# A change to a kernel

A Trainium2 kernel in raw Bass. Each change is traced through the code before it is run; then its result is given, and at the end why.

## The inputs

From the reference program:

~~~python
kernel_name = 'mk_adj_preln_d1_adj_256_28811c'
_drawn_inputs = setup_inputs
def setup_inputs(seed: int = 0):
    np.random.seed(seed)
    _w = jnp.asarray
    def _rec_inputs():
        import jax
        import jax.numpy as jnp
        _gk = jax.random.key(seed)
        x = -0.0005207 + 1.001 * jax.random.normal(jax.random.fold_in(_gk, 1), (8192, 256), jnp.float32)
        _w = (1.0 + jnp.arange(8192, dtype=jnp.float32)) ** -0.5
        _w = _w / _w.mean()
        _pij = jnp.clip(0.000488281 * _w[:, None] * _w[None, :], 0.0, 1.0)
        _a = jax.random.uniform(jax.random.fold_in(_gk, 2), (8192, 8192)) < _pij
        adj = _a.astype(jnp.int32)
        return x, adj
    x, adj = _rec_inputs()
    def _L0_gnn_setup():
        import jax, jax.numpy as jnp
        import numpy as np
        N, IN_DIM, OUT_DIM = (8192, 256, 256)
        NEG_INF = -1000000000.0
        key = jax.random.key(seed)
        k1, k2, k3, k4 = jax.random.split(key, 4)
        X = jax.random.normal(k1, (N, IN_DIM), dtype=jnp.float32)
        A = jax.random.randint(k2, (N, N), 0, 2).astype(jnp.int32)
        W_fc = jax.random.normal(k3, (IN_DIM, OUT_DIM), dtype=jnp.float32) * (1.0 / np.sqrt(IN_DIM))
        b_fc = jnp.zeros((OUT_DIM,), dtype=jnp.float32)
        w_att = jax.random.normal(k4, (2 * OUT_DIM,), dtype=jnp.float32) * (1.0 / np.sqrt(2 * OUT_DIM))
        b_att = jnp.zeros((), dtype=jnp.float32)
        return {'X': X, 'A': A, 'W_fc': W_fc, 'b_fc': b_fc, 'w_att': w_att, 'b_att': b_att}
    _L0_gnn_all = _L0_gnn_setup()
    _L0_gnn_in = {k: v for k, v in _L0_gnn_all.items() if k in ('W_fc', 'b_fc', 'w_att', 'b_att', )}
    del _L0_gnn_all
    return {
        "x": x,
        "adj": adj,
        "L0_gnn_W_fc": _L0_gnn_in["W_fc"],
        "L0_gnn_b_fc": _L0_gnn_in["b_fc"],
        "L0_gnn_w_att": _L0_gnn_in["w_att"],
        "L0_gnn_b_att": _L0_gnn_in["b_att"],
    }
def setup_inputs(seed=0):
    import zlib
    import numpy as np
    out = dict(_drawn_inputs(seed))
    spreads = {'L0_gnn_b_fc': (0.0, 0.1)}
    factors = {}
    for name, (base, spread) in spreads.items():
        noise = np.random.default_rng([zlib.crc32(name.encode()), seed]).standard_normal(out[name].shape)
        drawn = base * np.exp(spread * noise) if base else spread * noise
        out[name] = jnp.asarray(drawn.astype(out[name].dtype))
    for name, factor in factors.items():
        out[name] = (out[name] * factor).astype(out[name].dtype)
    return out
~~~

## The kernel

This version passes the check below. Parts that the changes do not touch are left out, as marked.

~~~python
from contextlib import ExitStack
import concourse.bass as bass
from concourse import mybir
ALU = mybir.AluOpType
ACT = mybir.ActivationFunctionType
AX = mybir.AxisListType
F32, F16, I32 = mybir.dt.float32, mybir.dt.float16, mybir.dt.int32
F8, BF16 = mybir.dt.float8e4, mybir.dt.bfloat16
P = 128
N = 8192
D = 256
NT = N // P
KH = D // P
LN_EPS = 1e-5
NV = D + 1
NE = D + 2
PITCH = 264
HIGH = PITCH
GT = 4
NG = NT // GT
DC = GT // 2
Q = 4
QP = P // Q
F = P // QP
CW = N // Q
PACK = 4
CWORDS = CW // PACK
PAIRS = NT // 2
QUARTER_ORDER = (0, 2, 1, 3)
RAW_TILES = 4
RAW = RAW_TILES * F
AHEAD = 6
RING = 4
UNROLL = 8
FIRST_ROWS = 3
JOIN = 8
STATS_AHEAD = {2: (3,), 3: (4,), 4: (5,), 5: (6, 7), 6: (8,), 7: (9, 10), 8: (11, 12), 9: (13,), 10: (14,), 11: (15,)}
EARLY_STEPS = {9: 3, 10: 1, 11: 2, 12: 3, 13: 3, 14: 3, 15: 5}
LAST_STEPS = 3
LAST_PIECE = 12
PIECES = [(0, 1), (1, 2), (2, 4)] + [(t, t + 4) for t in range(4, NT - LAST_PIECE, 4)] + [(NT - LAST_PIECE, NT)]
SHIFT = 8
TOP = 32768.0
TINY = 1e-20
RSTD_STEPS = 5
EPI_STEPS = 7
NEG_INF = -1e9
MAX_SPREAD = 6.0
MAX_DEPTH = 1e8
MIN_G, MAX_G = 1e-12, 1e15
GEN_STEPS = 7
def build(nc, x, adj, w_fc, b_fc, w_att, b_att, scratch, out):
    with ExitStack() as ctx:
        def sb(name, shape, dt=F32):
            return ctx.enter_context(nc.sbuf_tensor(name, shape, dt))
        def sem(name):
            return ctx.enter_context(nc.semaphore(name))
# ... lines 58 to 64 left out
        y_sums = sb("y_sums", [P, KH, NG])
# ... lines 66 to 69 left out
        y_t = sb("y_t", [P, 2, KH, GT * P])
        w_ext = sb("w_ext", [P, KH, NE])
# ... lines 72 to 74 left out
        ident = sb("ident", [P, P])
        ones_n = sb("ones_n", [P, P])
# ... lines 77 to 79 left out
        g_bound = sb("g_bound", [P, 1])
        inv_bound = sb("inv_bound", [P, 1])
        e_scale = sb("e_scale", [P, 1])
        extremes = sb("extremes", [P, 3])
        least = sb("least", [P, 2])
        max_row = sb("max_row", [3, 1])
        max_diag = sb("max_diag", [3, 3])
        shift_terms = sb("shift_terms", [P, 3])
        row_shift = sb("row_shift", [P, 1])
        checks = sb("checks", [P, 4])
        direct = sb("direct", [P, 1], I32)
        neg_m = sb("neg_m", [P, 1])
        s_dst = sb("s_dst", [P, NT])
# ... lines 93 to 99 left out
        g_ext = g_mem[:, SHIFT:]
        slots = g_mem[:].rearrange("p t c -> p (t c)").bitcast(F16).rearrange("p (t c) -> p t c", c=2 * PITCH)
        low, high = slots[:, :, 0:D], slots[:, :, HIGH:HIGH + D]
        high_e = slots[:, :, HIGH:HIGH + D + 2]
        e_high, e_low = slots[:, 0:NT, HIGH + D], slots[:, 0:NT, HIGH + D + 1]
        words = mask[:].rearrange("p f c -> p (f c)").bitcast(I32).rearrange("p (f a t) -> p f t a", f=F, a=QP)
        at = turned[:].rearrange("p h t f b -> p (h t f b)").bitcast(F8).rearrange("p (h t m r) -> p h t m r", h=RING, m=P, r=PACK)
# ... lines 107 to 112 left out
        w_prod, w_sq = w_work[:, 0:2], w_work[:, 2]
# ... lines 114 to 120 left out
        acc = ctx.enter_context(nc.psum_tensor("acc", [P, RING, 512], F32))
        turn_acc = ctx.enter_context(nc.psum_tensor("turn_acc", [P, 2, 512], F32))
        side_acc = ctx.enter_context(nc.psum_tensor("side_acc", [P, 2, 512], F32))
        g_acc = acc
        extremes_all = side_acc[:, 0, D:D + 3]
        weights_in = sem("weights_in")
        biases_in = sem("biases_in")
        x_in = [sem(f"x_in_{g}") for g in range(NG)]
# ... lines 129 to 131 left out
        stored = [sem(f"stored_{k}") for k in range(RING)]
        ident_ready = sem("ident_ready")
        consts = sem("consts")
        w_ready = sem("w_ready")
        w_sq_ready = sem("w_sq_ready")
        norms_psum = sem("norms_psum")
        norm_max = sem("norm_max")
# ... lines 139 to 144 left out
        y_dve = sem("y_dve")
        y_act = sem("y_act")
        yt_psum = sem("yt_psum")
        yt_ready = sem("yt_ready")
        g_psum = sem("g_psum")
        g_ready = sem("g_ready")
        y_sum_step = sem("y_sum_step")
        mean_rows_ready = sem("mean_rows_ready")
        g_mean_psum = sem("g_mean_psum")
        g_mean_ready = sem("g_mean_ready")
        extremes_ready = sem("extremes_ready")
        extremes_turned = sem("extremes_turned")
        max_step = sem("max_step")
        extremes_all_ready = sem("extremes_all_ready")
        neg_m_ready = sem("neg_m_ready")
        s_dst_kept = sem("s_dst_kept")
        e_ready = sem("e_ready")
        es_ready = sem("es_ready")
        hi_ready = sem("hi_ready")
        lo_dve = sem("lo_dve")
# ... lines 165 to 169 left out
        shift_step = sem("shift_step")
        check_step = sem("check_step")
# ... lines 172 to 190 left out
        out_rows = out.rearrange("(p t) d -> t p d", t=NT)
        def load_tile(i, slot):
            for q in QUARTER_ORDER:
                nc.gpsimd.dma_start(raw[q * QP:(q + 1) * QP, F * slot:F * (slot + 1)], adj_quarters[i, q]).then_inc(raw_in[slot], 16)
        def wait(eng, s, count):
            if not isinstance(count, int) or count > 0:
                eng.wait_ge(s, count)
        def is_direct(eng):
            eng.wait_ge(check_step, 6)
            return eng.value_load(direct[0:1, 0:1], min_val=0, max_val=1)
        block = ctx.enter_context(nc.Block())
        @block.sync
        def _(sp):
            sp.dma_start(g_ext[:, 0:DC, 0:D], x_groups[0][:, 0:DC]).then_inc(x_first_in, 16)
            for g in range(1, NG):
                sp.dma_start(g_ext[:, GT * g:GT * (g + 1), 0:D], x_groups[g]).then_inc(x_in[g], 16)
            def load_residual(i, slot):
                wait(sp, out_ready, i - RING + 1)
                sp.dma_start(x_res[:, slot], x_tiles[i]).then_inc(x_res_in[slot], 16)
            def store(i, slot):
                sp.wait_ge(out_ready, i + 1)
                sp.dma_start(out_tiles[i], y_out[:, slot]).then_inc(stored[slot], 16)
            def direct_rows():
                for i in range(RING):
                    load_residual(i, i)
                with sp.Fori(0, NT // RING - 1) as w:
                    for n in range(RING):
                        store(RING * w + n, n)
                        load_residual(RING * (w + 1) + n, n)
                for i in range(NT - RING, NT):
                    store(i, i % RING)
                for slot in range(RING):
                    sp.wait_ge(stored[slot], 16 * (NT // RING))
            def general_rows():
                sp.wait_ge(s_dst_kept, 1)
                sp.dma_start(scratch.rearrange("(p t) -> p t", t=NT), s_dst[:]).then_inc(gen_scratch, 16)
                sp.wait_ge(gen_scratch, 16)
                sp.wait_ge(transposed, FIRST_ROWS * F)
                sp.dma_start(gen_s_dst, scratch.partition_broadcast(P)).then_inc(gen_s_dst_in, 16)
                for slot in range(RAW_TILES):
                    sp.wait_ge(raw_in[slot], 16 * Q * (1 + (slot < AHEAD - RAW_TILES)))
                def row_tile(w):
                    wait(sp, gen_step, GEN_STEPS * (w - 1) + 4)
                    sp.dma_start(gen_adj, adj_rows[w]).then_inc(gen_adj_in, 16)
                    wait(sp, gen_out, w)
                    sp.dma_start(x_res[:, 0], x_rows[w]).then_inc(gen_x_in, 16)
                    sp.wait_ge(gen_out, w + 1)
                    sp.dma_start(out_rows[w], y_out[:, 0]).then_inc(gen_stored, 16)
                row_tile(0)
                with sp.Fori(1, NT) as w:
                    row_tile(w)
                sp.wait_ge(gen_stored, 16 * NT)
            with sp.If(is_direct(sp) > 0):
                direct_rows()
            with sp.Else():
                general_rows()
        @block.gpsimd
        def _(pool):
            nc.gpsimd.memset(ident[:], 0.0).then_inc(ident_ready, 1)
            pool.wait_ge(ident_ready, 1)
            nc.gpsimd.affine_select(out=ident[:], in_=ident[:], compare_op=ALU.not_equal, fill=1.0, base=0,
                                    pattern=[[-1, P]], channel_multiplier=1).then_inc(ident_ready, 1)
            pool.wait_ge(x_in[NG - 1], 16)
            for i in range(RAW_TILES):
                load_tile(i, i)
            for i in range(RAW_TILES, AHEAD):
                pool.wait_ge(masked, F * (i - RAW_TILES + 1))
                load_tile(i, i % RAW_TILES)
            def next_tile(i, slot):
                pool.wait_ge(masked, F * (i - RAW_TILES + 1))
                load_tile(i, slot)
            with pool.If(is_direct(pool) > 0):
                for i in range(AHEAD, 2 * RAW_TILES):
                    next_tile(i, i % RAW_TILES)
                with pool.Fori(2, NT // RAW_TILES) as w:
                    for n in range(RAW_TILES):
                        next_tile(RAW_TILES * w + n, n)
        @block.tensor
        def _(pe):
            pe.wait_ge(ident_ready, 2)
            def turn(g, k):
                pe.wait_ge(y_dve, DC * (g + 1))
                pe.wait_ge(y_act, (GT - DC) * (g + 1))
                wait(pe, yt_ready, KH * g)
                for h in range(KH):
                    for n in range(GT):
                        mm = nc.tensor.transpose(turn_acc[:, h, n * P:(n + 1) * P], y[:, k, n, h * P:(h + 1) * P], ident[:])
                    mm.then_inc(yt_psum, 1)
            def times_w(g, k, first=0, end=GT):
                pe.wait_ge(yt_ready, KH * (g + 1))
                for n in range(first, end):
                    wait(pe, g_ready, GT * (g - 1) + n + 1 + (n + 1) % 2)
                    for h in range(KH):
                        mm = nc.tensor.matmul(g_acc[:, n, 0:NE], y_t[:, k, h, n * P:(n + 1) * P], w_ext[:, h],
                                              start=(h == 0), stop=(h == KH - 1))
                    mm.then_inc(g_psum, 1)
            turn(0, 0)
            pe.wait_ge(w_ready, 1)
            for g in range(2):
                times_w(g, g, end=GT // 2)
                turn(g + 1, 1 - g)
                times_w(g, g, first=GT // 2)
            pe.wait_ge(w_sq_ready, 1)
            pe.wait_ge(consts, 2)
            for k in range(KH):
                mm = nc.tensor.matmul(side_acc[:, 0, 0:D], ones_n[:], w_sq[:, k], start=(k == 0), stop=(k == KH - 1))
            mm.then_inc(norms_psum, 1)
            with pe.Fori(1, NG // 2 - 1) as w:
                for k in range(2):
                    turn(2 * w + k + 1, 1 - k)
                    times_w(2 * w + k, k)
            turn(NG - 1, 1)
            times_w(NG - 2, 0)
            times_w(NG - 1, 1)
            pe.wait_ge(extremes_ready, 3)
            nc.tensor.transpose(side_acc[0:3, 0, 0:P], extremes[:], ident[:]).then_inc(extremes_turned, 1)
            pe.wait_ge(max_step, 2)
            nc.tensor.matmul(extremes_all, ones_n[0:3, :], max_diag[:], start=True, stop=True).then_inc(extremes_all_ready, 1)
            pe.wait_ge(mean_rows_ready, KH)
            for h in range(KH):
                mm = nc.tensor.matmul(side_acc[:, 1, 0:D], mean_rows[:, h], w_ext[:, h, 0:D], start=(h == 0), stop=(h == KH - 1))
            mm.then_inc(g_mean_psum, 1)
            def products(bank, slot, t):
                turned_t = at[:, slot, t // PACK, :, t % PACK]
                def low_product():
                    return nc.tensor.matmul(acc[:, bank, 0:D], turned_t, low[:, t], start=False, stop=False)
                def high_product():
                    return nc.tensor.matmul(acc[:, bank, 0:D + 2], turned_t, high_e[:, t], start=(t == 0), stop=(t == NT - 1))
                if t == 0:
                    high_product()
                    return low_product()
                low_product()
                return high_product()
            def direct_products():
                pe.wait_ge(es_ready, 3)
                for first, end in PIECES:
                    pe.wait_ge(lo_dve, end)
                    for row in range(FIRST_ROWS if end >= JOIN else FIRST_ROWS - 1):
                        if first == 0:
                            pe.wait_ge(transposed, F * (row + 1))
                        begin = first
                        if end == JOIN and row == FIRST_ROWS - 1:
                            pe.wait_ge(transposed, F * FIRST_ROWS)
                            begin = 0
                        for t in range(begin, end):
                            mm = products(row, row, t)
                        if end == NT:
                            mm.then_inc(summed, 1)
                def row_tile(i, bank, slot):
                    pe.wait_ge(transposed, F * (i + 1))
                    wait(pe, out_ready, i - RING + 1)
                    pe.nop(nofuse=True)
                    for t in range(NT):
                        mm = products(bank, slot, t)
                    mm.then_inc(summed, 1)
                for i in range(FIRST_ROWS, RING):
                    row_tile(i, i, i)
                with pe.Fori(1, NT // RING) as w:
                    for n in range(RING):
                        row_tile(RING * w + n, n, n)
            def general_products():
                pe.wait_ge(g_ready, NT)
                pe.wait_ge(gen_setup, 2)
                def row_tile(w):
                    pe.wait_ge(gen_exp, w + 1)
                    wait(pe, gen_out, w)
                    for t in range(NT + 1):
                        if t < NT:
                            wait(pe, gen_turn_ready, NT * w + t - 1)
                            nc.tensor.transpose(turn_acc[:, t % 2, 0:P], gen_blocks[:, t], ident[:]).then_inc(gen_turn_psum, 1)
                        if t > 0:
                            pe.wait_ge(gen_turn_ready, NT * w + t)
                            nc.tensor.matmul(acc[:, 0, 0:NV], gen_turned[:, (t - 1) % 2], g_ext[:, t - 1, 0:NV],
                                             start=(t == 1), stop=(t == NT)).then_inc(gen_product, 1)
# ... lines 365 to 371 left out
        @block.scalar
        def _(act):
            act.dma_start(g_ext[:, DC:GT, 0:D], x_groups[0][:, DC:GT]).then_inc(x_in[0], 16)
            act.dma_start(w_ext[:, :, 0:D], w_fc.rearrange("(k p) d -> p k d", p=P)).then_inc(weights_in, 16)
            act.dma_start(wa_b[:], w_att.partition_broadcast(P)).then_inc(weights_in, 16)
            act.dma_start(b_all[:], b_fc.partition_broadcast(P)).then_inc(biases_in, 16)
            act.dma_start(shift_terms[:, 0:1], b_att.partition_broadcast(P)).then_inc(biases_in, 16)
            act.preload_act_table(ACT.Sqrt)
            act.wait_ge(consts, 2)
            def deviation(g):
                act.wait_ge(var_ready, GT * (g + 1))
                nc.scalar.activation(std[:, bass.ds(GT * g, GT)], mean_var[:, bass.ds(g, 1), :, 1], ACT.Sqrt, bias=eps[:, 0:1]).then_inc(std_ready, 1)
            def centre(g, k, n):
                act.wait_ge(rstd_step, RSTD_STEPS * (g + 1))
                wait(act, yt_psum, KH * (g - 1))
                nc.scalar.activation(y[:, k, n], g_ext[:, bass.ds(GT * g + n, 1), 0:D], ACT.Relu,
                                     bias=neg_mean[:, bass.ds(g, 1), n - DC:n - DC + 1], scale=rstd[:, bass.ds(GT * g + n, 1)]).then_inc(y_act, 1)
            def turned_y(g, k):
                for h in range(KH):
                    act.wait_ge(yt_psum, KH * g + h + 1)
                    wait(act, g_psum, GT * (g - 1))
                    nc.scalar.activation(y_t[:, k, h], turn_acc[:, h], ACT.Relu, accum_out=y_sums[:, h, bass.ds(g, 1)]).then_inc(yt_ready, 1)
            def stored_g(g, m):
                act.wait_ge(g_psum, GT * g + 2 * m + 2)
                nc.scalar.activation(g_ext[:, bass.ds(GT * g + 2 * m, 2), 0:NE], g_acc[:, 2 * m:2 * m + 2, 0:NE], ACT.Copy).then_inc(g_ready, 2)
            deviation(0)
            for n in range(DC, GT):
                centre(0, 0, n)
            turned_y(0, 0)
            deviation(1)
            for n in range(DC, GT):
                centre(1, 1, n)
            stored_g(0, 0)
            turned_y(1, 1)
            deviation(2)
            stored_g(0, 1)
            for n in range(DC, GT):
                centre(2, 0, n)
            deviation(3)
            def group(g, k, centred=True, deviated=True):
                turned_y(g + 1, 1 - k)
                if deviated:
                    deviation(g + 3)
                if centred:
                    centre(g + 2, k, 2)
                stored_g(g, 0)
                if centred:
                    centre(g + 2, k, 3)
                stored_g(g, 1)
            group(1, 1)
            with act.Fori(1, 3) as w:
                for k in range(2):
                    group(2 * w + k, k)
            act.wait_ge(norm_max, 1)
            nc.scalar.activation(w_norm[:], w_norm_sq[:], ACT.Sqrt, scale=float(D * N)).then_inc(norm_root, 1)
            with act.Fori(3, NG // 2 - 2) as w:
                for k in range(2):
                    group(2 * w + k, k)
            group(NG - 4, 0)
            group(NG - 3, 1, deviated=False)
            group(NG - 2, 0, centred=False, deviated=False)
            stored_g(NG - 1, 0)
            stored_g(NG - 1, 1)
            act.preload_act_table(ACT.Exp)
            act.wait_ge(neg_m_ready, 1)
            nc.scalar.activation(e[:], g_ext[:, :, D], ACT.Exp, bias=neg_m[:, 0:1]).then_inc(e_ready, 1)
            def high_part(w, n):
                t = UNROLL * w + n
                wait(act, lo_dve, t - SHIFT + 1)
                nc.scalar.activation(high[:, t], g_ext[:, t, 0:D], ACT.Copy, scale=es[:, bass.ds(t, 1)]).then_inc(hi_ready, 1)
            act.wait_ge(es_ready, 1)
            for n in range(SHIFT):
                high_part(0, n)
            def direct_parts():
                with act.Fori(1, NT // UNROLL) as w:
                    for n in range(UNROLL):
                        high_part(w, n)
                act.wait_ge(g_mean_psum, 1)
                nc.scalar.activation(g_mean, side_acc[:, 1, 0:D], ACT.Copy).then_inc(g_mean_ready, 1)
            def general_exponentials():
                def row_tile(w):
                    act.wait_ge(gen_step, GEN_STEPS * w + 6)
                    nc.scalar.activation(gen_scores, gen_scores, ACT.Exp, bias=neg_row_max[:, 0:1]).then_inc(gen_exp, 1)
                    for t in range(NT):
                        act.wait_ge(gen_turn_psum, NT * w + t + 1)
                        wait(act, gen_product, NT * w + t - 1)
                        nc.scalar.activation(gen_turned[:, t % 2], turn_acc[:, t % 2, 0:P], ACT.Copy).then_inc(gen_turn_ready, 1)
                row_tile(0)
                with act.Fori(1, NT) as w:
                    row_tile(w)
# ... lines 462 to 466 left out
        def _(dve):
            nc.vector.memset(ones_n[:], 1.0 / N).then_inc(consts, 1)
            nc.vector.memset(eps[:], LN_EPS).then_inc(consts, 1)
            def statistics(g, n):
                nc.vector.bn_stats(stats[:, n], g_ext[:, GT * g + n, 0:D]).then_inc(stats_done, 1)
            def aggregate(g, n):
                nc.vector.bn_aggr(mean_var[:, g, n], stats[:, n]).then_inc(var_ready, 1)
# ... lines 474 to 491 left out
            def group_statistics(g, newton_of=None):
# ... lines 493 to 496 left out
                for n in range(GT + 1):
# ... lines 498 to 503 left out
                    if n > 0:
                        dve.wait_ge(stats_done, GT * g + n)
                        aggregate(g, n - 1)
            def centre(g):
                dve.wait_ge(rstd_step, RSTD_STEPS * g + 4)
                wait(dve, yt_psum, KH * (g - 1))
                for n in range(DC):
                    t = GT * g + n
                    nc.vector.tensor_scalar(y[:, g % 2, n], g_ext[:, t, 0:D], mean_var[:, g, n, 0:1], rstd[:, t:t + 1],
                                            ALU.subtract, ALU.mult).then_inc(y_dve, 1)
            def weights():
                dve.wait_ge(weights_in, 32)
                for j, half in ((0, 1), (1, 0)):
                    for k in range(KH):
                        last = nc.vector.tensor_tensor_reduce(out=w_prod[:, j, k], in0=w_ext[:, k, 0:D],
                                                              in1=wa_b[:, half * D:(half + 1) * D],
                                                              scale=1.0, scalar=0.0, op0=ALU.mult, op1=ALU.add,
                                                              accum_out=w_ext[:, k, D + j:D + j + 1])
                last.then_inc(w_ready, 1)
            def squares():
                nc.vector.tensor_tensor(w_sq, w_ext[:, :, 0:D], w_ext[:, :, 0:D], ALU.mult).then_inc(w_sq_ready, 1)
            def shift():
                dve.wait_ge(w_ready, 1)
                dve.wait_ge(biases_in, 32)
                for j in range(2):
                    nc.vector.tensor_tensor_reduce(out=w_prod[:, j, 0], in0=b_all[:], in1=wa_b[:, j * D:(j + 1) * D],
                                                   scale=1.0, scalar=0.0, op0=ALU.mult, op1=ALU.add,
                                                   accum_out=shift_terms[:, 1 + j:2 + j]).then_inc(shift_step, 1)
                dve.wait_ge(shift_step, 2)
                nc.vector.tensor_reduce(row_shift[:], shift_terms[:], AX.X, ALU.add).then_inc(shift_step, 1)
            def largest_norm():
                dve.wait_ge(norms_psum, 1)
                nc.vector.tensor_reduce(w_norm_sq[:], side_acc[:, 0, 0:D], AX.X, ALU.max).then_inc(norm_max, 1)
            def bound():
                dve.wait_ge(norm_root, 1)
                nc.vector.tensor_scalar(g_bound[:], w_norm[:], TINY, None, ALU.max).then_inc(bound_step, 1)
                dve.wait_ge(bound_step, 1)
                nc.vector.reciprocal(inv_bound[:], g_bound[:]).then_inc(bound_step, 1)
                dve.wait_ge(bound_step, 2)
                nc.vector.tensor_scalar(e_scale[:], inv_bound[:], TOP, None, ALU.mult).then_inc(bound_step, 1)
                nc.vector.tensor_scalar(checks[:, 2:3], g_bound[:], MIN_G, None, ALU.is_ge).then_inc(check_step, 1)
                nc.vector.tensor_scalar(checks[:, 3:4], g_bound[:], MAX_G, None, ALU.is_le).then_inc(check_step, 1)
            def mean_row():
                dve.wait_ge(yt_ready, KH * NG)
                nc.vector.tensor_reduce(y_sum[:], y_sums[:], AX.X, ALU.add).then_inc(y_sum_step, 1)
                dve.wait_ge(y_sum_step, 1)
                for h in range(KH):
                    nc.vector.tensor_scalar(mean_rows[:, h], ones_n[:], y_sum[:, h:h + 1], None, ALU.mult).then_inc(mean_rows_ready, 1)
            def make_mask(i, f, slot, use):
                dve.wait_ge(raw_in[slot], 16 * Q * use)
                wait(dve, transposed, F * (i - 1) + f + 1)
                dve.nop(nofuse=True)
                nc.vector.tensor_scalar(mask[:, f], raw[:, F * slot + f], 0.0, None, ALU.is_gt, saturate=False).then_inc(masked, 1)
            def transpose_mask(i, slot, f):
                dve.wait_ge(masked, F * i + f + 1)
                wait(dve, summed, i - RING + 1)
                nc.vector.transpose(turned[:, slot, :, f], words[:, f]).then_inc(transposed, 1)
            def first_masks(j):
                i, f = j // (2 * F), j % F
                if j // F % 2 == 0:
                    make_mask(i, f, i, 1)
                else:
                    transpose_mask(i, i, f)
            def newton_all(g):
                for step in range(RSTD_STEPS):
                    newton_step(g, step)
# ... lines 570 to 578 left out
            for g in range(2, NG):
# ... lines 580 to 582 left out
                if not ahead:
                    newton_all(g)
                centre(g)
                if g == 2:
                    squares()
                if g == 3:
                    shift()
                if g == 4:
# ... lines 591 to 597 left out
            for j in range(done, done + LAST_STEPS):
                first_masks(j)
            done += LAST_STEPS
            dve.wait_ge(g_ready, NT)
            nc.vector.tensor_reduce(extremes[:, 0:1], g_ext[:, :, D], AX.X, ALU.max).then_inc(extremes_ready, 1)
            nc.vector.tensor_reduce(least[:], g_ext[:, :, D:NE].rearrange("p t c -> p c t"), AX.X, ALU.min).then_inc(extremes_ready, 1)
            dve.wait_ge(extremes_ready, 2)
            nc.vector.tensor_scalar(extremes[:, 1:3], least[:], -1.0, None, ALU.mult).then_inc(extremes_ready, 1)
            nc.vector.tensor_copy(s_dst[:], g_ext[:, :, D]).then_inc(s_dst_kept, 1)
            dve.wait_ge(extremes_turned, 1)
            nc.vector.tensor_reduce(max_row[:], side_acc[0:3, 0, 0:P], AX.X, ALU.max).then_inc(max_step, 1)
            dve.wait_ge(max_step, 1)
            nc.vector.tensor_scalar(max_diag[:], ident[0:3, 0:3], max_row[:, 0:1], float(N), ALU.mult, ALU.mult).then_inc(max_step, 1)
            dve.wait_ge(extremes_all_ready, 1)
            nc.vector.tensor_scalar(neg_m[:], extremes_all[:, 0:1], -1.0, None, ALU.mult).then_inc(neg_m_ready, 1)
            spread, depth = checks[:, 0:1], checks[:, 1:2]
            nc.vector.tensor_scalar(spread, extremes_all[:, 0:1], extremes_all[:, 1:2], MAX_SPREAD, ALU.add, ALU.is_le).then_inc(check_step, 1)
            dve.wait_ge(shift_step, 3)
            nc.vector.scalar_tensor_tensor(depth, extremes_all[:, 1:2], extremes_all[:, 2:3], row_shift[:],
                                           ALU.add, ALU.subtract).then_inc(check_step, 1)
            dve.wait_ge(check_step, 4)
            nc.vector.tensor_scalar(depth, depth, MAX_DEPTH, None, ALU.is_le).then_inc(check_step, 1)
            dve.wait_ge(check_step, 5)
            nc.vector.tensor_reduce(direct[:], checks[:], AX.X, ALU.min).then_inc(check_step, 1)
            dve.wait_ge(bound_step, 3)
            dve.wait_ge(e_ready, 1)
            nc.vector.tensor_scalar(es[:], e[:], e_scale[:, 0:1], None, ALU.mult).then_inc(es_ready, 1)
            nc.vector.tensor_scalar(e_high, e[:], TOP, None, ALU.mult).then_inc(es_ready, 1)
            dve.wait_ge(es_ready, 2)
            nc.vector.scalar_tensor_tensor(e_low, e[:], TOP, e_high, ALU.mult, ALU.subtract).then_inc(es_ready, 1)
            def low_part(t):
                dve.wait_ge(hi_ready, t + 1)
                nc.vector.scalar_tensor_tensor(low[:, t], g_ext[:, t, 0:D], es[:, bass.ds(t, 1)], high[:, t],
                                               ALU.mult, ALU.subtract).then_inc(lo_dve, 1)
            def epilogue(w, n):
                i = RING * w + n
                dve.wait_ge(x_res_in[n], 16 * (w + 1))
                nc.vector.tensor_tensor(shifted, x_res[:, n], b_all[:], ALU.add).then_inc(epi_step, 1)
                dve.wait_ge(summed, i + 1)
                nc.vector.tensor_copy(e_sums[:], acc[:, n, D:NE]).then_inc(epi_step, 1)
                dve.wait_ge(epi_step, EPI_STEPS * i + 2)
                nc.vector.tensor_scalar(lonely[:], e_sums[:, 0:1], 0.0, None, ALU.is_equal).then_inc(epi_step, 1)
# ... lines 640 to 644 left out
                dve.wait_ge(g_mean_ready, 1)
                nc.vector.scalar_tensor_tensor(base, g_mean, lonely[:, 0:1], shifted, ALU.mult, ALU.add).then_inc(epi_step, 1)
                dve.wait_ge(epi_step, EPI_STEPS * i + 7)
                wait(dve, stored[n], 16 * w)
                nc.vector.scalar_tensor_tensor(y_out[:, n], acc[:, n, 0:D], rden[:, 0:1], base,
                                               ALU.mult, ALU.add).then_inc(out_ready, 1)
            def ring(w):
                for n in range(RING):
                    i = RING * w + n
                    for f in range(F):
                        make_mask(i, f, n, w + 1)
                    epilogue(w - 1, n)
                    for f in range(F):
                        transpose_mask(i, n, f)
            def low_parts(w):
                for n in range(UNROLL):
                    low_part(UNROLL * w + n)
            low_parts(0)
            for j in range(done, FIRST_ROWS * 2 * F):
                first_masks(j)
            def direct_rows():
                for f in range(F):
                    with dve.Fori(max(1, f * NT // UNROLL // F), (f + 1) * NT // UNROLL // F) as w:
                        low_parts(w)
                    make_mask(3, f, 3, 1)
                for f in range(F):
                    transpose_mask(3, 3, f)
                ring(1)
                with dve.Fori(2, NT // RING) as w:
                    ring(w)
                for n in range(RING):
                    epilogue(NT // RING - 1, n)
            def general_rows():
                nc.vector.tensor_scalar(e[:], g_ext[:, :, D + 1], row_shift[:, 0:1], None, ALU.add).then_inc(gen_setup, 1)
                dve.wait_ge(lo_dve, SHIFT)
                nc.vector.memset(g_ext[:, :, D], 1.0).then_inc(gen_setup, 1)
                dve.wait_ge(gen_setup, 2)
                dve.wait_ge(gen_s_dst_in, 16)
# ... lines 683 to 713 left out
_INS = ["x", "adj", "L0_gnn_W_fc", "L0_gnn_b_fc", "L0_gnn_w_att", "L0_gnn_b_att"]
def kernel(**inputs):
# ... lines 716 to 720 left out
    for name in _INS:
# ... lines 722 to 725 left out
        args.append(nc.dram_tensor(name, a.shape, mybir.dt.from_np(a.dtype), kind="ExternalInput").ap())
    args.append(nc.dram_tensor("scratch", (N,), F32, kind="Internal").ap())
    args.append(nc.dram_tensor("out", (N, D), F32, kind="ExternalOutput").ap())
# ... lines 729 to 732 left out
~~~

## The check

Each version is built for the chip and then run in the instruction-level simulator with its race detector on. The run must end, and the outputs must be finite and agree with the reference within bounds. A version can fail by a data race, a semaphore race, a deadlock, NaN or inf, wrong values, a read of memory that it has not written, or a refusal by the build. The simulator fills memory that was never written with NaN and refuses most reads of bytes that still belong to an earlier tile.

## Change 1, to the kernel above

~~~diff
--- before.py
+++ after.py
@@ -33,16 +33,17 @@
 RING = 4
 UNROLL = 8
 FIRST_ROWS = 3
-JOIN = 8
 STATS_AHEAD = {2: (3,), 3: (4,), 4: (5,), 5: (6, 7), 6: (8,), 7: (9, 10), 8: (11, 12), 9: (13,), 10: (14,), 11: (15,)}
 EARLY_STEPS = {9: 3, 10: 1, 11: 2, 12: 3, 13: 3, 14: 3, 15: 5}
-LAST_STEPS = 3
+LAST_STEPS = 4
 LAST_PIECE = 12
-PIECES = [(0, 1), (1, 2), (2, 4)] + [(t, t + 4) for t in range(4, NT - LAST_PIECE, 4)] + [(NT - LAST_PIECE, NT)]
+EARLY_PIECES = [(1, 2), (2, 4), (4, 8)]
+PIECES = [(t, t + 4) for t in range(8, NT - LAST_PIECE, 4)] + [(NT - LAST_PIECE, NT)]
 SHIFT = 8
 TOP = 32768.0
 TINY = 1e-20
 RSTD_STEPS = 5
+WARM_FIRST, WARM_EXTREMES, WARM_PARTS = 40, 4, 8
 EPI_STEPS = 7
 NEG_INF = -1e9
 MAX_SPREAD = 6.0
@@ -80,10 +81,11 @@
         g_bound = sb("g_bound", [P, 1])
         inv_bound = sb("inv_bound", [P, 1])
         e_scale = sb("e_scale", [P, 1])
-        extremes = sb("extremes", [P, 3])
+        extremes = sb("extremes", [P, 2])
         least = sb("least", [P, 2])
-        max_row = sb("max_row", [3, 1])
-        max_diag = sb("max_diag", [3, 3])
+        max_row = sb("max_row", [1, 1])
+        least_row = sb("least_row", [2, 1])
+        least_diag = sb("least_diag", [2, 2])
         shift_terms = sb("shift_terms", [P, 3])
         row_shift = sb("row_shift", [P, 1])
         checks = sb("checks", [P, 4])
@@ -122,7 +124,10 @@
         turn_acc = ctx.enter_context(nc.psum_tensor("turn_acc", [P, 2, 512], F32))
         side_acc = ctx.enter_context(nc.psum_tensor("side_acc", [P, 2, 512], F32))
         g_acc = acc
-        extremes_all = side_acc[:, 0, D:D + 3]
+        max_all = side_acc[:, 0, D:D + 1]
+        one = ones_n[0:2]
+        spare_early, spare_late = side_acc[:, 1, 0:P], turn_acc[:, 0, 0:P]
+        least_turned, least_all = turn_acc[0:2, 1, 0:P], turn_acc[:, 1, P:P + 2]
         weights_in = sem("weights_in")
         biases_in = sem("biases_in")
         x_in = [sem(f"x_in_{g}") for g in range(NG)]
@@ -132,6 +137,7 @@
         stored = [sem(f"stored_{k}") for k in range(RING)]
         ident_ready = sem("ident_ready")
         consts = sem("consts")
+        units = sem("units")
         w_ready = sem("w_ready")
         w_sq_ready = sem("w_sq_ready")
         norms_psum = sem("norms_psum")
@@ -155,7 +161,12 @@
         extremes_ready = sem("extremes_ready")
         extremes_turned = sem("extremes_turned")
         max_step = sem("max_step")
-        extremes_all_ready = sem("extremes_all_ready")
+        max_all_ready = sem("max_all_ready")
+        least_ready = sem("least_ready")
+        least_turned_psum = sem("least_turned_psum")
+        least_step = sem("least_step")
+        least_all_ready = sem("least_all_ready")
+        early_products = sem("early_products")
         neg_m_ready = sem("neg_m_ready")
         s_dst_kept = sem("s_dst_kept")
         e_ready = sem("e_ready")
@@ -196,12 +207,13 @@
             if not isinstance(count, int) or count > 0:
                 eng.wait_ge(s, count)
         def is_direct(eng):
-            eng.wait_ge(check_step, 6)
+            eng.wait_ge(check_step, 7)
             return eng.value_load(direct[0:1, 0:1], min_val=0, max_val=1)
         block = ctx.enter_context(nc.Block())
         @block.sync
         def _(sp):
             sp.dma_start(g_ext[:, 0:DC, 0:D], x_groups[0][:, 0:DC]).then_inc(x_first_in, 16)
+            sp.dma_start(w_ext[:, :, 0:D], w_fc.rearrange("(k p) d -> p k d", p=P)).then_inc(weights_in, 16)
             for g in range(1, NG):
                 sp.dma_start(g_ext[:, GT * g:GT * (g + 1), 0:D], x_groups[g]).then_inc(x_in[g], 16)
             def load_residual(i, slot):
@@ -226,6 +238,7 @@
                 sp.dma_start(scratch.rearrange("(p t) -> p t", t=NT), s_dst[:]).then_inc(gen_scratch, 16)
                 sp.wait_ge(gen_scratch, 16)
                 sp.wait_ge(transposed, FIRST_ROWS * F)
+                sp.wait_ge(early_products, 1)
                 sp.dma_start(gen_s_dst, scratch.partition_broadcast(P)).then_inc(gen_s_dst_in, 16)
                 for slot in range(RAW_TILES):
                     sp.wait_ge(raw_in[slot], 16 * Q * (1 + (slot < AHEAD - RAW_TILES)))
@@ -276,6 +289,17 @@
                     for n in range(GT):
                         mm = nc.tensor.transpose(turn_acc[:, h, n * P:(n + 1) * P], y[:, k, n, h * P:(h + 1) * P], ident[:])
                     mm.then_inc(yt_psum, 1)
+            def turn_by_tile(g, k):
+                wait(pe, yt_ready, KH * g)
+                for n in range(GT):
+                    if n < DC:
+                        pe.wait_ge(y_dve, DC * g + n + 1)
+                    else:
+                        pe.wait_ge(y_act, (GT - DC) * g + n - DC + 1)
+                    for h in range(KH):
+                        mm = nc.tensor.transpose(turn_acc[:, h, n * P:(n + 1) * P], y[:, k, n, h * P:(h + 1) * P], ident[:])
+                        if n == GT - 1:
+                            mm.then_inc(yt_psum, 1)
             def times_w(g, k, first=0, end=GT):
                 pe.wait_ge(yt_ready, KH * (g + 1))
                 for n in range(first, end):
@@ -284,12 +308,16 @@
                         mm = nc.tensor.matmul(g_acc[:, n, 0:NE], y_t[:, k, h, n * P:(n + 1) * P], w_ext[:, h],
                                               start=(h == 0), stop=(h == KH - 1))
                     mm.then_inc(g_psum, 1)
-            turn(0, 0)
+            def idle_turns(out, count):
+                for _ in range(count):
+                    nc.tensor.transpose(out, ident[:], ident[:])
+            idle_turns(spare_early, WARM_FIRST)
+            turn_by_tile(0, 0)
             pe.wait_ge(w_ready, 1)
-            for g in range(2):
-                times_w(g, g, end=GT // 2)
-                turn(g + 1, 1 - g)
-                times_w(g, g, first=GT // 2)
+            for g, before in ((0, GT - 1), (1, GT // 2)):
+                times_w(g, g, end=before)
+                turn_by_tile(g + 1, 1 - g)
+                times_w(g, g, first=before)
             pe.wait_ge(w_sq_ready, 1)
             pe.wait_ge(consts, 2)
             for k in range(KH):
@@ -302,37 +330,55 @@
             turn(NG - 1, 1)
             times_w(NG - 2, 0)
             times_w(NG - 1, 1)
-            pe.wait_ge(extremes_ready, 3)
-            nc.tensor.transpose(side_acc[0:3, 0, 0:P], extremes[:], ident[:]).then_inc(extremes_turned, 1)
-            pe.wait_ge(max_step, 2)
-            nc.tensor.matmul(extremes_all, ones_n[0:3, :], max_diag[:], start=True, stop=True).then_inc(extremes_all_ready, 1)
             pe.wait_ge(mean_rows_ready, KH)
             for h in range(KH):
                 mm = nc.tensor.matmul(side_acc[:, 1, 0:D], mean_rows[:, h], w_ext[:, h, 0:D], start=(h == 0), stop=(h == KH - 1))
             mm.then_inc(g_mean_psum, 1)
+            pe.wait_ge(extremes_ready, 1)
+            nc.tensor.transpose(side_acc[0:1, 0, 0:P], extremes[:, 0:1], ident[:])
+            idle_turns(spare_late, WARM_EXTREMES)
+            pe.wait_ge(extremes_ready, 2)
+            nc.tensor.transpose(side_acc[0:1, 0, P:2 * P], extremes[:, 1:2], ident[:]).then_inc(extremes_turned, 1)
+            pe.wait_ge(units, 1)
+            pe.wait_ge(max_step, 1)
+            nc.tensor.matmul(max_all, one[0:1], max_row[:], start=True, stop=True).then_inc(max_all_ready, 1)
+            pe.wait_ge(least_ready, 1)
+            nc.tensor.transpose(least_turned, least[:], ident[:]).then_inc(least_turned_psum, 1)
+            idle_turns(spare_late, WARM_PARTS)
+            def turned_tile(slot, t):
+                return at[:, slot, t // PACK, :, t % PACK]
+            def low_product(bank, slot, t):
+                return nc.tensor.matmul(acc[:, bank, 0:D], turned_tile(slot, t), low[:, t], start=False, stop=False)
+            def high_product(bank, slot, t):
+                return nc.tensor.matmul(acc[:, bank, 0:D + 2], turned_tile(slot, t), high_e[:, t], start=(t == 0), stop=(t == NT - 1))
             def products(bank, slot, t):
-                turned_t = at[:, slot, t // PACK, :, t % PACK]
-                def low_product():
-                    return nc.tensor.matmul(acc[:, bank, 0:D], turned_t, low[:, t], start=False, stop=False)
-                def high_product():
-                    return nc.tensor.matmul(acc[:, bank, 0:D + 2], turned_t, high_e[:, t], start=(t == 0), stop=(t == NT - 1))
                 if t == 0:
-                    high_product()
-                    return low_product()
-                low_product()
-                return high_product()
+                    high_product(bank, slot, t)
+                    return low_product(bank, slot, t)
+                low_product(bank, slot, t)
+                return high_product(bank, slot, t)
+            pe.wait_ge(transposed, FIRST_ROWS * F)
+            pe.wait_ge(hi_ready, 1)
+            pe.wait_ge(es_ready, 3)
+            for row in range(FIRST_ROWS):
+                high_product(row, row, 0)
+            pe.wait_ge(lo_dve, 1)
+            for row in range(FIRST_ROWS):
+                low_product(row, row, 0)
+            for first, end in EARLY_PIECES:
+                pe.wait_ge(lo_dve, end)
+                for row in range(FIRST_ROWS):
+                    for t in range(first, end):
+                        mm = products(row, row, t)
+                if first == 1:
+                    pe.wait_ge(least_step, 2)
+                    nc.tensor.matmul(least_all, one, least_diag[:], start=True, stop=True).then_inc(least_all_ready, 1)
+            mm.then_inc(early_products, 1)
             def direct_products():
-                pe.wait_ge(es_ready, 3)
                 for first, end in PIECES:
                     pe.wait_ge(lo_dve, end)
-                    for row in range(FIRST_ROWS if end >= JOIN else FIRST_ROWS - 1):
-                        if first == 0:
-                            pe.wait_ge(transposed, F * (row + 1))
-                        begin = first
-                        if end == JOIN and row == FIRST_ROWS - 1:
-                            pe.wait_ge(transposed, F * FIRST_ROWS)
-                            begin = 0
-                        for t in range(begin, end):
+                    for row in range(FIRST_ROWS):
+                        for t in range(first, end):
                             mm = products(row, row, t)
                         if end == NT:
                             mm.then_inc(summed, 1)
@@ -372,7 +418,6 @@
         @block.scalar
         def _(act):
             act.dma_start(g_ext[:, DC:GT, 0:D], x_groups[0][:, DC:GT]).then_inc(x_in[0], 16)
-            act.dma_start(w_ext[:, :, 0:D], w_fc.rearrange("(k p) d -> p k d", p=P)).then_inc(weights_in, 16)
             act.dma_start(wa_b[:], w_att.partition_broadcast(P)).then_inc(weights_in, 16)
             act.dma_start(b_all[:], b_fc.partition_broadcast(P)).then_inc(biases_in, 16)
             act.dma_start(shift_terms[:, 0:1], b_att.partition_broadcast(P)).then_inc(biases_in, 16)
@@ -386,11 +431,13 @@
                 wait(act, yt_psum, KH * (g - 1))
                 nc.scalar.activation(y[:, k, n], g_ext[:, bass.ds(GT * g + n, 1), 0:D], ACT.Relu,
                                      bias=neg_mean[:, bass.ds(g, 1), n - DC:n - DC + 1], scale=rstd[:, bass.ds(GT * g + n, 1)]).then_inc(y_act, 1)
+            def turned_half(g, k, h):
+                act.wait_ge(yt_psum, KH * g + h + 1)
+                wait(act, g_psum, GT * (g - 1))
+                nc.scalar.activation(y_t[:, k, h], turn_acc[:, h], ACT.Relu, accum_out=y_sums[:, h, bass.ds(g, 1)]).then_inc(yt_ready, 1)
             def turned_y(g, k):
                 for h in range(KH):
-                    act.wait_ge(yt_psum, KH * g + h + 1)
-                    wait(act, g_psum, GT * (g - 1))
-                    nc.scalar.activation(y_t[:, k, h], turn_acc[:, h], ACT.Relu, accum_out=y_sums[:, h, bass.ds(g, 1)]).then_inc(yt_ready, 1)
+                    turned_half(g, k, h)
             def stored_g(g, m):
                 act.wait_ge(g_psum, GT * g + 2 * m + 2)
                 nc.scalar.activation(g_ext[:, bass.ds(GT * g + 2 * m, 2), 0:NE], g_acc[:, 2 * m:2 * m + 2, 0:NE], ACT.Copy).then_inc(g_ready, 2)
@@ -398,16 +445,25 @@
             for n in range(DC, GT):
                 centre(0, 0, n)
             turned_y(0, 0)
+            act.wait_ge(weights_in, 32)
+            nc.scalar.activation(w_sq, w_ext[:, :, 0:D], ACT.Square).then_inc(w_sq_ready, 1)
             deviation(1)
             for n in range(DC, GT):
                 centre(1, 1, n)
             stored_g(0, 0)
-            turned_y(1, 1)
+            turned_half(1, 1, 0)
             deviation(2)
+            turned_half(1, 1, 1)
             stored_g(0, 1)
             for n in range(DC, GT):
                 centre(2, 0, n)
             deviation(3)
+            turned_y(2, 0)
+            stored_g(1, 0)
+            deviation(4)
+            for n in range(DC, GT):
+                centre(3, 1, n)
+            stored_g(1, 1)
             def group(g, k, centred=True, deviated=True):
                 turned_y(g + 1, 1 - k)
                 if deviated:
@@ -418,7 +474,6 @@
                 if centred:
                     centre(g + 2, k, 3)
                 stored_g(g, 1)
-            group(1, 1)
             with act.Fori(1, 3) as w:
                 for k in range(2):
                     group(2 * w + k, k)
@@ -520,8 +575,6 @@
                                                               scale=1.0, scalar=0.0, op0=ALU.mult, op1=ALU.add,
                                                               accum_out=w_ext[:, k, D + j:D + j + 1])
                 last.then_inc(w_ready, 1)
-            def squares():
-                nc.vector.tensor_tensor(w_sq, w_ext[:, :, 0:D], w_ext[:, :, 0:D], ALU.mult).then_inc(w_sq_ready, 1)
             def shift():
                 dve.wait_ge(w_ready, 1)
                 dve.wait_ge(biases_in, 32)
@@ -583,8 +636,6 @@
                 if not ahead:
                     newton_all(g)
                 centre(g)
-                if g == 2:
-                    squares()
                 if g == 3:
                     shift()
                 if g == 4:
@@ -598,27 +649,18 @@
             for j in range(done, done + LAST_STEPS):
                 first_masks(j)
             done += LAST_STEPS
+            dve.wait_ge(mean_rows_ready, KH)
+            nc.vector.memset(one, 1.0).then_inc(units, 1)
+            dve.wait_ge(g_ready, NT - GT)
+            nc.vector.tensor_reduce(extremes[:, 0:1], g_ext[:, 0:NT - GT, D], AX.X, ALU.max).then_inc(extremes_ready, 1)
+            dve.wait_ge(g_psum, NT)
+            nc.vector.tensor_reduce(extremes[:, 1:2], g_acc[:, :, D], AX.X, ALU.max).then_inc(extremes_ready, 1)
+            dve.wait_ge(extremes_turned, 1)
+            nc.vector.tensor_reduce(max_row[:], side_acc[0:1, 0, 0:2 * P], AX.X, ALU.max).then_inc(max_step, 1)
+            dve.wait_ge(max_all_ready, 1)
+            nc.vector.tensor_scalar(neg_m[:], max_all, -1.0, None, ALU.mult).then_inc(neg_m_ready, 1)
             dve.wait_ge(g_ready, NT)
-            nc.vector.tensor_reduce(extremes[:, 0:1], g_ext[:, :, D], AX.X, ALU.max).then_inc(extremes_ready, 1)
-            nc.vector.tensor_reduce(least[:], g_ext[:, :, D:NE].rearrange("p t c -> p c t"), AX.X, ALU.min).then_inc(extremes_ready, 1)
-            dve.wait_ge(extremes_ready, 2)
-            nc.vector.tensor_scalar(extremes[:, 1:3], least[:], -1.0, None, ALU.mult).then_inc(extremes_ready, 1)
-            nc.vector.tensor_copy(s_dst[:], g_ext[:, :, D]).then_inc(s_dst_kept, 1)
-            dve.wait_ge(extremes_turned, 1)
-            nc.vector.tensor_reduce(max_row[:], side_acc[0:3, 0, 0:P], AX.X, ALU.max).then_inc(max_step, 1)
-            dve.wait_ge(max_step, 1)
-            nc.vector.tensor_scalar(max_diag[:], ident[0:3, 0:3], max_row[:, 0:1], float(N), ALU.mult, ALU.mult).then_inc(max_step, 1)
-            dve.wait_ge(extremes_all_ready, 1)
-            nc.vector.tensor_scalar(neg_m[:], extremes_all[:, 0:1], -1.0, None, ALU.mult).then_inc(neg_m_ready, 1)
-            spread, depth = checks[:, 0:1], checks[:, 1:2]
-            nc.vector.tensor_scalar(spread, extremes_all[:, 0:1], extremes_all[:, 1:2], MAX_SPREAD, ALU.add, ALU.is_le).then_inc(check_step, 1)
-            dve.wait_ge(shift_step, 3)
-            nc.vector.scalar_tensor_tensor(depth, extremes_all[:, 1:2], extremes_all[:, 2:3], row_shift[:],
-                                           ALU.add, ALU.subtract).then_inc(check_step, 1)
-            dve.wait_ge(check_step, 4)
-            nc.vector.tensor_scalar(depth, depth, MAX_DEPTH, None, ALU.is_le).then_inc(check_step, 1)
-            dve.wait_ge(check_step, 5)
-            nc.vector.tensor_reduce(direct[:], checks[:], AX.X, ALU.min).then_inc(check_step, 1)
+            nc.vector.tensor_reduce(least[:], g_ext[:, :, D:NE].rearrange("p t c -> p c t"), AX.X, ALU.min).then_inc(least_ready, 1)
             dve.wait_ge(bound_step, 3)
             dve.wait_ge(e_ready, 1)
             nc.vector.tensor_scalar(es[:], e[:], e_scale[:, 0:1], None, ALU.mult).then_inc(es_ready, 1)
@@ -659,9 +701,31 @@
             def low_parts(w):
                 for n in range(UNROLL):
                     low_part(UNROLL * w + n)
-            low_parts(0)
-            for j in range(done, FIRST_ROWS * 2 * F):
-                first_masks(j)
+            spread, depth = checks[:, 0:1], checks[:, 1:2]
+            low_part(0)
+            dve.wait_ge(least_turned_psum, 1)
+            nc.vector.tensor_reduce(least_row[:], least_turned, AX.X, ALU.min).then_inc(least_step, 1)
+            low_part(1)
+            dve.wait_ge(least_step, 1)
+            nc.vector.tensor_scalar(least_diag[:], ident[0:2, 0:2], least_row[:, 0:1], None, ALU.mult).then_inc(least_step, 1)
+            low_part(2)
+            nc.vector.tensor_copy(s_dst[:], g_ext[:, :, D]).then_inc(s_dst_kept, 1)
+            low_part(3)
+            dve.wait_ge(least_all_ready, 1)
+            dve.wait_ge(neg_m_ready, 1)
+            nc.vector.tensor_scalar(spread, least_all[:, 0:1], neg_m[:, 0:1], -MAX_SPREAD, ALU.add, ALU.is_ge).then_inc(check_step, 1)
+            dve.wait_ge(shift_step, 3)
+            nc.vector.tensor_scalar(depth, least_all[:, 0:1], row_shift[:, 0:1], None, ALU.add).then_inc(check_step, 1)
+            low_part(4)
+            dve.wait_ge(check_step, 4)
+            nc.vector.scalar_tensor_tensor(depth, least_all[:, 1:2], -MAX_DEPTH, depth, ALU.subtract, ALU.add).then_inc(check_step, 1)
+            low_part(5)
+            dve.wait_ge(check_step, 5)
+            nc.vector.tensor_scalar(depth, depth, 0.0, None, ALU.is_ge).then_inc(check_step, 1)
+            low_part(6)
+            dve.wait_ge(check_step, 6)
+            nc.vector.tensor_reduce(direct[:], checks[:], AX.X, ALU.min).then_inc(check_step, 1)
+            low_part(7)
             def direct_rows():
                 for f in range(F):
                     with dve.Fori(max(1, f * NT // UNROLL // F), (f + 1) * NT // UNROLL // F) as w:
~~~

### Trace

1. Diff in order.
   - Constants: `JOIN` goes, `LAST_STEPS` 4, `EARLY_PIECES` plus `PIECES` from t=8, warm-up counts.
   - Buffers: `extremes` [P,2], `max_row` [1,1], `least_row`, `least_diag`. PSUM views: `max_all` (side_acc bank 0), `spare_early` (side_acc bank 1), `spare_late` (turn_acc bank 0), `least_turned` and `least_all` (turn_acc bank 1). `one = ones_n[0:2]`.
   - Semaphores: `units`, `max_all_ready`, `least_*`, `early_products`; `is_direct` waits for 7.
   - SP: takes the `w_fc` load; general path waits for `early_products`.
   - PE: `turn_by_tile`, idle transposes, new split in group 0, g_mean moved up, extremes in parts, early products before the branch.
   - ACT: `w_sq` by Square, `turned_half`, unrolled group 1.
   - DVE: `squares` gone, maximum partly from `g_acc`, checks between low parts.

2. `weights_in` now gets 16 from SP and 16 from ACT. Can a wait be met by the wrong one? Both waits (DVE `weights`, ACT before Square) ask for 32, the whole total, so both loads are complete.

3. `w_sq` on ACT reads `w_ext[:, :, 0:D]`; DVE's accumulators write columns D and D+1, so bytes are disjoint. PE waits `w_sq_ready` 1. `w_prod` and `w_sq` are separate parts of `w_work`; the storage of `w_work` is left out.

4. Start of PE. Forty transposes write side_acc bank 1 after `ident_ready` 2; nothing reads it until g_mean, which starts afresh on the same engine. `turn_by_tile(0,0)`: y_dve 1, 2, then y_act 1, 2. `yt_psum` rises at n=3 for h=0 and h=1. After h=0 the only remaining write is bank 1, so ACT reading bank 0 meets no writer.

5. Groups 0 and 1, possible deadlock. PE `times_w(0, end=3)` needs yt_ready 2 and no g_ready (n=3 gives 0), giving g_psum 3. `turn_by_tile(1,1)` needs y_act 4; ACT runs `centre(1)` before `stored_g(0,0)` (g_psum 2). Tile 3 gives g_psum 4. `times_w(1,1,end=2)` needs yt_ready 4 and g_ready 2. ACT supplies these by `stored_g(0,0)` and then `turned_half(1,1,*)`, with `deviation(2)` (var_ready 12) between the two halves. DVE's group 2 statistics must precede its centre(2), and that centre waits rstd_step 14 and yt_psum 2. Order inside the omitted DVE lines is not visible, but no printed dependence of var_ready 12 on yt_ready 4 exists. PE then turns group 2 with y_act 6, done before `turned_y(2,0)`. `stored_g(1,0)` asks g_psum 6, already reached. Tiles 2 and 3 need g_ready 4 from `stored_g(0,1)`. `stored_g(1,1)` asks 8. Middle groups are unchanged.

6. Masks. EARLY_STEPS sum to 3+1+2+3+3+3+5 = 20; with 4 that is 24 = FIRST_ROWS*2*F, with F=4. j=23 is `transpose_mask(2,2,3)`. The removed final loop therefore has nothing left, and `transposed` reaches 12 before PE needs it.

7. `one` overwrites two partitions of `ones_n`. Readers: the norms matmul (DVE waited norms_psum in `largest_norm`) and `mean_row`'s products (DVE waits mean_rows_ready 2). The calls sit in omitted lines; the wait for mean_rows_ready orders the second. PE waits `units` before using it.

8. Idle transposes on turn_acc bank 0 late: last ACT reader is `turned_y(15)`. PE has waited mean_rows_ready 2, which DVE gives after yt_ready 32. That closes it.

9. Maximum. DVE reads `g_ext[:, 0:60, D]` after g_ready 60, disjoint from tiles 60..63 being stored. It then reads `g_acc[:, :, D]` in banks 0..3 at g_psum 64. ACT's `stored_g(15,0)` (62) reads banks 0, 1, and `stored_g(15,1)` (64) reads banks 2, 3. Does anything order the two readers? DVE's g_ready wait is only 60, so no. No byte is written, so there is no ordinary data race and the values are right. The Trainium skill (PSUM) states that a ScalarE read with a VectorE read of one bank and quadrant raises a collision and may return wrong data on silicon. Whether the simulator's detector reports two reads is not shown. This stays open.

10. Are `acc` banks free for the early products? PE waited extremes_ready 2, after the DVE read, and hi_ready 1, after ACT's stores in its strict FIFO. Closed for writers.

11. max path: both transposes fill side_acc[0, 0:256]; the DVE waits extremes_turned 1, raised by the second and later one. K=1 matmul of 1.0 by the maximum gives it on all partitions. ACT and DVE read only after their semaphores. `least_turned` and `least_all` share turn_acc bank 1, but PE writes the second after least_step 2, after DVE's read. Idle turns are in bank 0.

12. Wait cycle around early products. ACT's high parts 0..7 need no lo_dve. DVE: low 0, least_turned_psum (issued before PE's product waits), step 1, low 1, step 2. PE piece (1,2) needs lo_dve 2, then least_step 2, then raises least_all_ready. DVE waits for that after low 3. Pieces (2,4), (4,8) follow. No cycle.

13. Products: es_ready 3 and hi_ready 1 precede the first high product, with start at t=0 over D+2 columns; low follows. Tiles 1..7 early, 8..63 later: each once, `summed` at the end. Banks 0, 1, 2 hold separate groups; row 3 uses bank 3.

14. Moved `s_dst` copy. `high[:, t]` covers fp16 264..519, words 132..259, of g_mem tile t. For t≥8 this hits column D of g_ext tile t-8. Tiles 8 on are written by `direct_parts`; its branch is in omitted lines, under `is_direct` by its name, waiting check_step 7, behind the copy. Tiles 0..7 land below g_ext. The e columns sit at word 260, beyond column 257.

15. Checks: bound 2, spread 3, depth 4, sum 5, compare 6, reduce 7. min−max ≥ −6 and min0+min1+shift+1e8 ≥ 0 equal the old tests. Each dependent step waits; each has at most one PSUM tensor input.

16. Weighing. Counts, bytes and values close. The riskiest new access is DVE's read of `g_acc[:, :, D]` beside ACT's reads. `dve.wait_ge(g_psum, NT)` orders it after its writers, and PE's `extremes_ready` 2 orders it before the next ones. Only a read-against-read bank report could fail it, as B. A pass is the likelier forecast.

Verdict before the run: it passes the check (chance of passing: 66 in 100).

### Result

The version failed with a data race.

~~~text
PsumBankConflict: PSUM bank conflict (core 0): DVE READ(acc) and the earlier Activation READ(acc) both use PSUM bank 0, partitions 0-31, and nothing orders them: the earlier instruction is Activation instruction #117 and engine DVE is only synchronized with Activation instructions through #116.
Prior Instruction I-2995 : ACT Activation out=[dt.float32@g_mem_set+17952:[[19008, 128], [264, 2], [1, 258]]] in=[dt.float32@acc_set:[[2048, 128], [512, 2], [1, 258]], 0, 1, 0] func=ActivationFunctionType.Copy  update:S[g_ready]+=2
Current Instruction I-4302 : DVE TensorReduce wait:S[g_psum]>=64 out=[dt.float32@extremes_set+1:[[2, 128], [1, 1]]] in=[dt.float32@acc_set+256:[[2048, 128], [512, 4]]] op=AluOpType.max axis=AxisListType.X  update:S[extremes_ready]++1
Prior Instruction Traceback:
  File 
~~~

## Trying a fix

Step 9 found this: Activation #117, I-2995, is `stored_g(NG - 1, 0)` reading banks 0 and 1 for tiles 60 and 61; I-4302 is the `g_acc[:, :, D]` maximum. `g_psum` 64 orders neither final ACT read, so DVE needs `g_ready` 64, covering banks 0 to 3.

~~~diff
--- before.py
+++ after.py
@@ -655,4 +655,5 @@
             nc.vector.tensor_reduce(extremes[:, 0:1], g_ext[:, 0:NT - GT, D], AX.X, ALU.max).then_inc(extremes_ready, 1)
             dve.wait_ge(g_psum, NT)
+            dve.wait_ge(g_ready, NT)
             nc.vector.tensor_reduce(extremes[:, 1:2], g_acc[:, :, D], AX.X, ALU.max).then_inc(extremes_ready, 1)
             dve.wait_ge(extremes_turned, 1)
~~~

ACT raises `g_ready` to 64 only after both last PSUM reads, and neither waits for the maximum, so no cycle arises. `extremes_ready` 2 still guards the banks before the early products. The wait also places the last `g_ext` stores before `neg_m_ready` and the exponential that reads them. No buffer or count changes. The remaining risk is a later fault, hidden so far, in the early products or in storage whose declarations are left out. Chance of passing: 82 in 100.

The patched version passed the check.

The run confirms that `g_ready` 64 before the second maximum removes the bank conflict and that no other fault stops the check; the patched version was not run on a chip. The wait cures the fault. It gives up the overlap of the second maximum with ACT's last two stores, though that maximum still reads `g_acc`. DVE's `g_psum` wait is now redundant, since ACT's stores wait for those counts.

## Why change 1 failed

The deciding rule is on the Trainium skill's PSUM page: ScalarE and VectorE may not use one PSUM bank and 32-partition quadrant at once, two reads included. Before the change, `dve.wait_ge(g_ready, NT)` stood before the maximum, which read `g_ext` only.

That wait also protected a second place. ACT's Exp reads `g_ext[:, :, D]`, tiles 60 to 63 included, and needs the completion of ACT's own last two stores. Issue order on one engine does not give it. In the failing version `neg_m_ready` implied only `g_ready` 60; with the patch it implies 64 again. The check stopped at the bank conflict, so no run shows this likely second fault alone.

A chip would be harmed when the PSUM reads overlap: that page reports `PSUM_COLLISION`, status 1004 and mostly wrong data for colliding readers. This kernel on a chip is not run.

The trace in hindsight. Step 9 found the exact pair, saw that `g_ready` 60 does not order it, and cited the PSUM page on reads against reads. It then set aside an ordinary data race because no byte is written, and left open whether the detector reports two reads. The result shows that it does: the check reports this PSUM bank conflict as a data race. Step 16 then ranked a certain missing order below a pass. Its `g_psum` wait orders only PE's writes before the read, not ACT's reads.

No step visited the Exp that reads `g_ext[:, :, D]`, the likely second fault; the forecast of the try saw that the added DVE wait places the last stores before it.

Step 10's closing by ACT's FIFO holds, since `hi_ready` 1 is raised on completion of an ACT instruction issued after both last stores. PE's `least_ready` wait closes it too, as DVE raises it after `g_ready` 64.

To carry over. When a read is moved from an SBUF copy to the PSUM banks it is copied from, check that an order separates it from every other engine's reads and writes of the same bank and 32-partition quadrant. Also recheck what later same-engine readers inherited from the wait that was lowered.
